# A change to a kernel

A Trainium2 kernel in raw Bass. Each change is traced through the code before it is run; then its result is given, and at the end why.

## The inputs

The reference program's inputs, by name, type and shape:

~~~text
x: float32 [2048, 64]
adj: int32 [2048, 2048]
L0_gnn_W: float32 [64, 64]
L0_gnn_a: float32 [128, 1]
L1_gnn_w_k: float32 [64, 8]
L1_gnn_w_q: float32 [64, 8]
L2_gnn_W: float32 [64, 64]
L2_gnn_a: float32 [128, 1]
L3_gnn_W: float32 [64, 64]
L3_gnn_a: float32 [128, 1]
~~~

## The kernel

This version passes the check below. Parts that the changes do not touch are left out, as marked.

~~~python
from contextlib import ExitStack
import concourse.bass as bass
from concourse import mybir
ALU = mybir.AluOpType
# ... lines 5 to 10 stand in the diff
    PART = 128
    F = 64
    N = x_in.shape[1] // F * PART
    NT = N // PART
    GT = 4
    NG = NT // GT
    GW = GT * PART
    FV = F + 1
    E = 8
    NL = 3
    LW = 2 * F + 2
    STACK = 9 * E
# ... lines 23 to 31 stand in the diff
        def sem(name):
            return ctx.enter_context(nc.semaphore(name))
        adj = sb("adj", [PART, NG, NT, GW], U8)
        prob = sb("prob", [PART, NG, NT, GW], F32)
        x = sb("x", [PART, NT, F], F32)
        y = sb("y", [PART, NT, F], F32)
        val = sb("val", [PART, 2, NT, FV], F32)
        wts = sb("wts", [F, NL * LW + 2 * E], F32)
        a_rep = [prob[0:F, 0, al, 0:PART + 2] for al in range(NL)]
        w_src = sb("w_src", [F, NL, PART], F32)
        w_ext = sb("w_ext", [F, NL, F + 2], F32)
# ... lines 43 to 67 stand in the diff
        q_stack = y[:, :, :].bitcast(BF16)[:, :, 0:STACKM]
        mx = sb("mx", [PART, 3, NT], F32)
# ... lines 70 to 76 stand in the diff
            return slice(g * GT, (g + 1) * GT)
        SLOT = [0, 1, 0]
        x_loaded = sem("x_loaded")
        w_loaded = sem("w_loaded")
        adj_loaded = [sem(f"adj_loaded{n}") for n in range(NG * 4)]
        stored = sem("stored")
        zeroed = sem("zeroed")
        ident_ready = sem("ident_ready")
        consts_ready = sem("consts_ready")
        arep_ready = sem("arep_ready")
        wa_done = sem("wa_done")
# ... lines 88 to 94 stand in the diff
        dmax_one = sem("dmax_one")
        dmax_spread = sem("dmax_spread")
        dmax_ready = sem("dmax_ready")
        shift_ready = sem("shift_ready")
        tr_done = sem("tr_done")
        xT_ready = sem("xT_ready")
        wh_done = sem("wh_done")
        src_done = sem("src_done")
        d_ready = sem("d_ready")
        relu_ready = sem("relu_ready")
        r_ready = sem("r_ready")
        b_ready = sem("b_ready")
# ... lines 107 to 112 stand in the diff
        neg_ready = sem("neg_ready")
        e_ready = sem("e_ready")
        y0_ready = sem("y0_ready")
        y_ready = sem("y_ready")
# ... lines 117 to 125 stand in the diff
        kq_step = sem("kq_step")
# ... lines 127 to 142 stand in the diff
            if layer == 0:
                return 2 * g
            if layer == "h":
                return 2 * g + 1
            return 2 * NG + (layer - 1) * NG + g
        def turn_at(al, g):
            return {0: 0, "h": 1, 1: 2, 2: 3}[al] * NG + g
        LAYER = [0, 2, 3]
        TERM = [1.0, 0.5, 0.0, 1.0 / 6.0]
        block = ctx.enter_context(nc.Block())
        @block.sync
        def _(sp):
            sp.dma_start(x[:, :, :], x_in.rearrange("p (t f) -> p t f", f=F)).then_inc(x_loaded, 16)
            sp.dma_start(wts[:, :], weights_in).then_inc(w_loaded, 16)
            for g in range(NG):
                sp.wait_ge(x_ready, 3 * NG + g + 1)
                sp.dma_start(out[:, g * GT * F:(g + 1) * GT * F],
                             x[:, tiles(g), :].rearrange("p t f -> p (t f)")).then_inc(stored, 16)
            sp.wait_ge(stored, 16 * NG)
        def norm_pool(pool, i, is_h):
            b = i % 2
            pool.wait_ge(mv_ready, i + 1)
            if is_h:
# ... lines 166 to 179 stand in the diff
            for g in range(NG):
                for c in range(4):
                    pool.dma_start(adj[:, g, 4 * c:4 * c + 4, :],
                                   adj_in[g, :, 4 * c * GW:(4 * c + 4) * GW].rearrange("p (t i) -> p t i", i=GW),
                                   max_dma_last_dim=8192).then_inc(adj_loaded[4 * g + c], 16)
                    if g == 0 and c == 0:
# ... lines 186 to 191 stand in the diff
            for layer in range(1, 4):
                for g in range(NG):
# ... lines 194 to 200 stand in the diff
            act.wait_ge(d_ready, k + 1)
            act.activation(b_col[:, al % 2, tiles(g)], d_col[:, tiles(g)], ACT.Exp, bias=shift[:, al, 2:3],
                           scale=1.0 - slopes[al]).then_inc(b_ready, 1)
            act.activation(val[:, SLOT[al], tiles(g), F], d_col[:, tiles(g)], ACT.Exp, bias=shift[:, al, 3:4],
                           scale=slopes[al]).then_inc(weight_ready, 1)
        def row_act(act, al, g):
            k = al * NG + g
            act.wait_ge(src_done, k + 1)
            act.activation(r_row[:, g, :], psum[:, SRC, :], ACT.Relu, bias=shift[:, al, 1:2],
                           scale=1.0 - slopes[al]).then_inc(relu_ready, 1)
            act.wait_ge(relu_ready, k + 1)
            act.activation(r_row[:, g, :], r_row[:, g, :], ACT.Exp, scale=-1.0).then_inc(r_ready, 1)
        def elu_act(act, al, g):
            k = al * NG + g
            act.wait_ge(h_ready, k + 1)
# ... lines 216 to 232 stand in the diff
                    act.wait_ge(stackT_done, 2 * g + which + 1)
                    act.activation(dst[0:STACKM, g, :], turned_stack(which), ACT.Copy).then_inc(stackT_ready, 1)
            for g in range(NG):
                act.wait_ge(mT_done, g + 1)
# ... lines 237 to 247 stand in the diff
        def _(act):
# ... lines 249 to 269 stand in the diff
                    layer1_act(act)
# ... lines 271 to 280 stand in the diff
                    dve.wait_ge(adj_loaded[4 * g + jt // 4], 16)
            dve.scalar_tensor_tensor(out=prob[:, g, jt, :], in0=r_row[:, g, :], scalar=b_col[:, al % 2, jt:jt + 1],
                                     in1=adj[:, g, jt, :], op0=ALU.max, op1=ALU.mult).then_inc(p_ready, 1)
        def elu_dve(dve, al, g, step):
            k = al * NG + g
            b = k % 2
            a = acc(g)
            if step == 0:
                dve.wait_ge(acc_done, k + 1)
                dve.reciprocal(rinv[:, tiles(g)], a[:, :, F]).then_inc(rinv_ready, 1)
            if step == 1:
                dve.wait_ge(rinv_ready, k + 1)
                dve.tensor_tensor(h[:, b], a[:, :, 0:F], rinv[:, tiles(g)].unsqueeze(2).to_broadcast([PART, GT, F]),
                                  ALU.mult).then_inc(h_ready, 1)
            if step == 2:
                dve.wait_ge(h_ready, k + 1)
                dve.scalar_tensor_tensor(out=y[:, tiles(g), :], in0=h[:, b], scalar=0.0, in1=x[:, tiles(g), :],
                                         op0=ALU.max, op1=ALU.add).then_inc(y0_ready, 1)
            if step == 3:
                dve.wait_ge(e_ready, k + 1)
                dve.wait_ge(y0_ready, k + 1)
                dve.scalar_tensor_tensor(out=y[:, tiles(g), :], in0=e[:, b], scalar=-1.0, in1=y[:, tiles(g), :],
                                         op0=ALU.add, op1=ALU.add).then_inc(y_ready, 1)
        def norm_dve(dve, i, g, step, src, dst, given, count, done):
            b = i % 2
            if step == 0:
                dve.wait_ge(given, count)
                for q in range(GT):
                    last = dve.bn_stats(stats[:, b, q, :], src[:, g * GT + q, 0:F])
                last.then_inc(stats_ready, 1)
            if step == 1:
                dve.wait_ge(stats_ready, i + 1)
                for q in range(GT):
                    last = dve.bn_aggr(mv[:, b, q, :], stats[:, b, q, :])
# ... lines 315 to 323 stand in the diff
            norm_dve(dve, norm_at(layer, g), g, step, y, x, y_ready, layer * NG + g + 1, x_ready)
        def d_dve(dve, al, g):
            dve.wait_ge(wh_done, al * NG + g + 1)
            dve.tensor_copy(d_col[:, tiles(g)], wh(g if al == 0 else WH)[:, :, F + 1]).then_inc(d_ready, 1)
        def values_dve(dve, al, g):
            dve.wait_ge(weight_ready, al * NG + g + 1)
# ... lines 330 to 335 stand in the diff
            n = 6 * g
            dve.tensor_copy(kq[:, 0], src).then_inc(kq_step, 1)
            for a in range(3):
                n += 1
                dve.wait_ge(kq_step, n)
                dve.tensor_copy(kq_part[:, a], kq[:, a]).then_inc(kq_step, 1)
                if a < 2:
                    n += 1
                    dve.wait_ge(kq_step, n)
                    dve.tensor_tensor(kq[:, a + 1], kq[:, a], kq_part[:, a], ALU.subtract).then_inc(kq_step, 1)
            dve.wait_ge(kq_step, n + 1)
            ks = k_stack[:, tiles(g), 0:STACK].rearrange("p t (a c e) -> p t a c e", a=3, c=3)
            qs = q_stack[:, tiles(g), 0:STACK].rearrange("p t (a c e) -> p t a c e", a=3, c=3)
            for a in range(3):
                dve.tensor_copy(ks[:, :, a, :, :], kq_part[:, a, :, 0:E].unsqueeze(2).to_broadcast([PART, GT, 3, E]))
                last = dve.tensor_copy(qs[:, :, :, a, :],
                                       kq_part[:, a, :, E:2 * E].unsqueeze(2).to_broadcast([PART, GT, 3, E]))
# ... lines 353 to 394 stand in the diff
                dve.tensor_copy(k_stack[:, :, STACK + a], mx[:, a, :]).then_inc(m_step, 1)
                if a < 2:
# ... lines 397 to 410 stand in the diff
                    product_dve(dve, n, g)
                    if n == 3:
                        for step in range(3):
                            layer_norm_dve(dve, 1, g, step)
                        d_dve(dve, 1, g)
                        values_dve(dve, 1, g)
        @block.vector
# ... lines 418 to 427 stand in the diff
                o = al * LW + 2 * F
                dve.tensor_copy(w_ext[:, al, 0:F], wts[:, al * LW:al * LW + F])
                dve.tensor_copy(a_rep[al][:, 0:PART], wts[:, o:o + 1].to_broadcast([F, PART]))
                last = dve.tensor_copy(a_rep[al][:, PART:PART + 2], wts[:, o:o + 2])
            last.then_inc(arep_ready, 1)
            dve.wait_ge(wa_done, 1)
            for al in range(NL):
                wa = psum[0:F, 5 + al, 0:PART + 2]
                dve.tensor_copy(w_src[:, al, :], wa[:, 0:PART])
                last = dve.tensor_copy(w_ext[:, al, F:F + 2], wa[:, PART:PART + 2])
            last.then_inc(wcopy_ready, 1)
# ... lines 439 to 445 stand in the diff
            dve.tensor_reduce(dmax[:, :], d_col[:, :], AX_X, ALU.max).then_inc(dmax_part, 1)
            dve.wait_ge(dmax_turned, 1)
            dve.tensor_reduce(dmax1[:, :], psum[0:1, MISC, 0:PART], AX_X, ALU.max).then_inc(dmax_one, 1)
            dve.wait_ge(dmax_spread, 1)
            dve.tensor_copy(shift[:, 0, 0:1], psum[:, MISC, 384:385]).then_inc(dmax_ready, 1)
            dve.wait_ge(dmax_ready, 1)
            for al in range(NL):
                if al == 1:
                    dve.wait_ge(bound_ready, 1)
                c = shift[:, al, 0:1]
                dve.tensor_scalar(shift[:, al, 1:2], c, 1.0 - slopes[al], None, ALU.mult).then_inc(shift_ready, 1)
                dve.tensor_scalar(shift[:, al, 2:3], c, slopes[al] - 1.0, None, ALU.mult).then_inc(shift_ready, 1)
                dve.tensor_scalar(shift[:, al, 3:4], c, -slopes[al], None, ALU.mult).then_inc(shift_ready, 1)
            for g in range(NG):
                values_dve(dve, 0, g)
            for al in range(NL):
                for g in range(NG):
                    for jt in range(NT):
# ... lines 464 to 468 left out
                if al != 1:
                    for jt in range(NT):
# ... lines 471 to 473 left out
        def turn_pe(pe, n, src, g, given, count):
            pe.wait_ge(given, count)
            if n > 0:
                pe.wait_ge(xT_ready, n)
            for q in range(GT):
                last = pe.transpose(psum[0:F, TR, q * PART:(q + 1) * PART], src[:, g * GT + q, 0:F], ident[:, :])
            last.then_inc(tr_done, 1)
        def wh_pe(pe, al, g):
            k = al * NG + g
            pe.wait_ge(xT_ready, turn_at(al, g) + 1)
# ... lines 484 to 505 stand in the diff
            if al == 1:
# ... lines 507 to 533 stand in the diff
            return last
        def layer1_pe(pe):
            for g in range(NG):
                pe.wait_ge(stacks_ready, g + 1)
                if g == 0:
                    pe.wait_ge(relu_ready, NG)
                for which, stack in ((0, k_stack), (1, q_stack)):
                    if g > 0:
# ... lines 542 to 600 stand in the diff
            src_pe(pe, al, g)
        @block.tensor
        def _(pe):
            pe.wait_ge(arep_ready, 1)
            pe.wait_ge(w_loaded, 16)
            for al in range(NL):
                last = pe.matmul(psum[0:F, 5 + al, 0:PART + 2], wts[:, al * LW + F:al * LW + 2 * F], a_rep[al],
                                 start=True, stop=True)
            last.then_inc(wa_done, 1)
            pe.wait_ge(ident_ready, 1)
            pe.wait_ge(x_loaded, 16)
            pe.wait_ge(wcopy_ready, 1)
            for g in range(NG):
                turn_pe(pe, turn_at(0, g), x, g, x_loaded, 16)
                wh_pe(pe, 0, g)
            pe.wait_ge(wsq_ready, 1)
# ... lines 617 to 623 stand in the diff
            for g in range(NG):
                src_pe(pe, 0, g)
            for al in range(NL):
                for g in range(NG):
                    group_sums_pe(pe, al, g)
                if al == 0:
                    group_pe(pe, 0, NG - 1)
                    layer1_pe(pe)
def kernel(x, adj, L0_gnn_W, L0_gnn_a, L1_gnn_w_k, L1_gnn_w_q, L2_gnn_W, L2_gnn_a, L3_gnn_W, L3_gnn_a):
    import numpy as np
    import concourse.bacc as bacc
# ... lines 635 to 637 left out
    part, group = 128, 512
    x_rows = np.ascontiguousarray(np.asarray(x).reshape(n // part, part, f).transpose(1, 0, 2)).reshape(part, -1)
    adj_t = np.ascontiguousarray(np.asarray(adj).T.reshape(n // part, part, n // group, group).transpose(2, 1, 0, 3))
    adj_t = adj_t.reshape(n // group, part, -1)
    columns = []
    for w, a in ((L0_gnn_W, L0_gnn_a), (L2_gnn_W, L2_gnn_a), (L3_gnn_W, L3_gnn_a)):
# ... lines 644 to 650 stand in the diff
    out = nc.dram_tensor("out_rows", x_rows.shape, _mybir.dt.float32, kind="ExternalOutput").ap()
    graph_layers(nc, *args, out, slopes=(0.2, 0.2, 0.01))
    got = run_bass_kernel_spmd(nc, [arrays], core_ids=[0]).results[0]["out_rows"]
    return np.ascontiguousarray(np.asarray(got).reshape(part, n // part, f).transpose(1, 0, 2)).reshape(n, f)
~~~

## The check

Each version is built for the chip and then run in the instruction-level simulator with its race detector on. The run must end, and the outputs must be finite and agree with the reference within bounds. A version can fail by a data race, a semaphore race, a deadlock, NaN or inf, wrong values, a read of memory that it has not written, or a refusal by the build. The simulator fills memory that was never written with NaN and refuses most reads of bytes that still belong to an earlier tile.

## Change 1, to the kernel above

~~~diff
--- before.py
+++ after.py
@@ -5,6 +5,8 @@
 ACT = mybir.ActivationFunctionType
 F32 = mybir.dt.float32
 BF16 = mybir.dt.bfloat16
+F16 = mybir.dt.float16
+F8 = mybir.dt.float8e4
 U8 = mybir.dt.uint8
 AX_X = mybir.AxisListType.X
 def graph_layers(nc, x_in, adj_in, weights_in, out, slopes):
@@ -23,9 +25,12 @@
     STACKM = STACK + 3
     SCORE_SCALE = 1.0 / float(E) ** 0.5
     LN_EPS = 1e-5
-    NORM_SCALE = 2.0 ** 40
-    LN_BOUND = 2.0801
-    HALF_LN_SCALE = 0.5 * 40 * 0.6931471805599453
+    LENGTH_BOUND = float(F) ** 0.5 * 1.001
+    HALF = F * 2
+    VP = 2 * FV
+    PART_SCALE = 2.0 ** 12
+    LN_PART_SCALE = 12 * 0.6931471805599453
+    HIDE = 2.0 ** 40
     with ExitStack() as ctx:
         def sb(name, shape, dt):
             return ctx.enter_context(nc.sbuf_tensor(name, shape, dt))
@@ -43,25 +48,32 @@
         w_dst2 = sb("w_dst2", [F, NL], F32)
         ident = sb("ident", [PART, PART], F32)
         identb = sb("identb", [PART, PART], BF16)
+        hide = sb("hide", [PART, PART], BF16)
         ones = sb("ones", [F, PART], F32)
-        cst = sb("cst", [PART, 4], F32)
-        xT = sb("xT", [F, NG, GW], F32)
+        cst = sb("cst", [PART, 2], F32)
+        powers = sb("powers", [PART, 2, GT], F32)
+        xT = sb("xT", [PART, NG, GW], F32)
+        sumsT = sb("sumsT", [FV, 2, GW], F32)
         r_row = sb("r_row", [PART, NG, GW], F32)
         stackT = r_row[:, :, :].rearrange("p g i -> p (g i)").bitcast(BF16).rearrange("p (w g i) -> p w g i", w=2, g=NG)
         kT, qT = stackT[0:STACKM, 0], stackT[0:STACKM, 1]
+        prob16 = prob[:, :, :, :].bitcast(F16).rearrange("p g t (a i) -> p g t a i", a=2)
+        val16 = val[:, :, :, :].bitcast(F16)
+        hidden = adj[:, :, :, :].bitcast(F8)
+        row_max = xT
         d_col = sb("d_col", [PART, NT], F32)
         b_col = sb("b_col", [PART, 2, NT], F32)
         dmax = sb("dmax", [PART, 1], F32)
         dmax1 = sb("dmax1", [1, 1], F32)
         shift = sb("shift", [PART, NL, 4], F32)
-        ln_norm = sb("ln_norm", [PART, NL], F32)
+        w_norm = sb("w_norm", [PART, NL], F32)
+        w_norm2 = sb("w_norm2", [PART, NL], F32)
         rinv = sb("rinv", [PART, NT], F32)
         h = sb("h", [PART, 2, GT, F], F32)
         e = sb("e", [PART, 2, GT, F], F32)
         stats = sb("stats", [PART, 2, GT, 6], F32)
         mv = sb("mv", [PART, 2, GT, 2], F32)
-        v, lnv, r0, sq, vsq, corr, rstd = (sb(n, [PART, 2, GT], F32) for n in
-                                           ("v", "lnv", "r0", "sq", "vsq", "corr", "rstd"))
+        v, rstd = (sb(n, [PART, 2, GT], F32) for n in ("v", "rstd"))
         kq = sb("kq", [PART, 3, GT, 2 * E], F32)
         kq_part = sb("kq_part", [PART, 3, GT, 2 * E], BF16)
         k_stack = sb("k_stack", [PART, NT, STACKM], BF16)
@@ -70,7 +82,11 @@
         psum = ctx.enter_context(nc.psum_tensor("psum", [PART, 8, 512], F32))
         TR, SRC, WH, MISC = 4, 5, 6, 7
         def acc(b):
-            return psum[:, b, 0:GT * FV].rearrange("p (t f) -> p t f", f=FV)
+            return psum[:, 2 + b % 2, 0:GT * FV].rearrange("p (t f) -> p t f", f=FV)
+        def first_sums(q):
+            return psum[:, q // 2, (q % 2) * VP:(q % 2) * VP + HALF + 1]
+        def product_sums(k, q):
+            return psum[:, k % 2, q * HALF:(q + 1) * HALF]
         def wh(b):
             return psum[:, b, 0:GT * (F + 2)].rearrange("p (t f) -> p t f", f=F + 2)
         def tiles(g):
@@ -88,7 +104,7 @@
         wcopy_ready = sem("wcopy_ready")
         wsq_ready = sem("wsq_ready")
         wnorm_done = sem("wnorm_done")
-        lnnorm_ready = sem("lnnorm_ready")
+        wnorm_ready = sem("wnorm_ready")
         bound_ready = sem("bound_ready")
         dmax_part = sem("dmax_part")
         dmax_turned = sem("dmax_turned")
@@ -107,6 +123,8 @@
         weight_ready = sem("weight_ready")
         val_ready = sem("val_ready")
         p_ready = sem("p_ready")
+        sums_done = sem("sums_done")
+        sumsT_ready = sem("sumsT_ready")
         acc_done = sem("acc_done")
         rinv_ready = sem("rinv_ready")
         h_ready = sem("h_ready")
@@ -117,9 +135,7 @@
         stats_ready = sem("stats_ready")
         mv_ready = sem("mv_ready")
         v_ready = sem("v_ready")
-        lnv_ready = sem("lnv_ready")
-        r0_ready = sem("r0_ready")
-        newton = sem("newton")
+        rstd_ready = sem("rstd_ready")
         x_ready = sem("x_ready")
         hn_ready = sem("hn_ready")
         kq_done = sem("kq_done")
@@ -127,16 +143,24 @@
         stacks_ready = sem("stacks_ready")
         stackT_done = sem("stackT_done")
         stackT_ready = sem("stackT_ready")
+        parts_step = sem("parts_step")
+        hidden_ready = sem("hidden_ready")
+        adj_back = sem("adj_back")
         max_scores = sem("max_scores")
+        rowmax_ready = sem("rowmax_ready")
+        rowmax_turned = sem("rowmax_turned")
         mx_ready = sem("mx_ready")
         m_step = sem("m_step")
         mT_done = sem("mT_done")
         mT_ready = sem("mT_ready")
         scores_done = sem("scores_done")
         exp_done = sem("exp_done")
+        first_part = sem("first_part")
         pa_ready = sem("pa_ready")
         va_done = sem("va_done")
-        va_rinv = sem("va_rinv")
+        va_read = sem("va_read")
+        rows_ready = sem("rows_ready")
+        va_part = sem("va_part")
         va_ready = sem("va_ready")
         res_ready = sem("res_ready")
         def norm_at(layer, g):
@@ -166,14 +190,8 @@
                 pool.tensor_scalar(v[:, b, :], mv[:, b, :, 1], float(F), 1e-24, ALU.mult, ALU.max).then_inc(v_ready, 1)
             else:
                 pool.tensor_scalar(v[:, b, :], mv[:, b, :, 1], LN_EPS, None, ALU.add).then_inc(v_ready, 1)
-            pool.wait_ge(r0_ready, i + 1)
-            pool.tensor_tensor(sq[:, b, :], r0[:, b, :], r0[:, b, :], ALU.mult).then_inc(newton, 1)
-            pool.wait_ge(newton, 4 * i + 1)
-            pool.tensor_tensor(vsq[:, b, :], sq[:, b, :], v[:, b, :], ALU.mult).then_inc(newton, 1)
-            pool.wait_ge(newton, 4 * i + 2)
-            pool.tensor_scalar(corr[:, b, :], vsq[:, b, :], -0.5, 1.5, ALU.mult, ALU.add).then_inc(newton, 1)
-            pool.wait_ge(newton, 4 * i + 3)
-            pool.tensor_tensor(rstd[:, b, :], corr[:, b, :], r0[:, b, :], ALU.mult).then_inc(newton, 1)
+            pool.wait_ge(v_ready, i + 1)
+            pool.tensor_tensor(rstd[:, b, :], v[:, b, :], powers[:, 0, :], ALU.pow).then_inc(rstd_ready, 1)
         @block.gpsimd
         def _(pool):
             pool.memset(ident[:, :], 0.0).then_inc(zeroed, 1)
@@ -186,6 +204,10 @@
                         pool.wait_ge(zeroed, 1)
                         pool.affine_select(out=ident[:, :], in_=ident[:, :], compare_op=ALU.not_equal, fill=1.0,
                                            base=0, pattern=[[-1, PART]], channel_multiplier=1).then_inc(ident_ready, 1)
+            pool.wait_ge(wnorm_ready, 1)
+            pool.tensor_tensor(w_norm2[:, 1:NL], w_norm[:, 1:NL], powers[:, 1, 0:NL - 1], ALU.pow).then_inc(wnorm_ready, 1)
+            pool.wait_ge(wnorm_ready, 2)
+            pool.tensor_scalar(shift[:, 1:NL, 0], w_norm2[:, 1:NL], LENGTH_BOUND, 1e-6, ALU.mult, ALU.add).then_inc(bound_ready, 1)
             for g in range(NG):
                 norm_pool(pool, norm_at(0, g), False)
                 norm_pool(pool, norm_at("h", g), True)
@@ -194,7 +216,7 @@
                     norm_pool(pool, norm_at(layer, g), False)
         def turned_act(act, n, g):
             act.wait_ge(tr_done, n + 1)
-            act.activation(xT[:, g, :], psum[0:F, TR, :], ACT.Copy).then_inc(xT_ready, 1)
+            act.activation(xT[0:F, g, :], psum[0:F, TR, :], ACT.Copy).then_inc(xT_ready, 1)
         def weights_act(act, al, g):
             k = al * NG + g
             act.wait_ge(shift_ready, 3 * (al + 1))
@@ -216,17 +238,24 @@
             act.activation(e[:, k % 2], h[:, k % 2], ACT.Relu, scale=-1.0).then_inc(neg_ready, 1)
             act.wait_ge(neg_ready, k + 1)
             act.activation(e[:, k % 2], e[:, k % 2], ACT.Exp, scale=-1.0).then_inc(e_ready, 1)
-        def norm_act(act, i, is_h):
-            b = i % 2
-            act.wait_ge(v_ready, i + 1)
-            act.activation(lnv[:, b, :], v[:, b, :], ACT.Ln, scale=NORM_SCALE if is_h else 1.0).then_inc(lnv_ready, 1)
-            act.wait_ge(lnv_ready, i + 1)
-            act.activation(r0[:, b, :], lnv[:, b, :], ACT.Exp, scale=-0.5,
-                           bias=cst[:, 1:2] if is_h else cst[:, 0:1]).then_inc(r0_ready, 1)
         def next_inputs_act(act, al, g):
             turned_act(act, turn_at(al, g), g)
             weights_act(act, al, g)
             row_act(act, al, g)
+        def hide_act(act, g):
+            act.wait_ge(p_ready, (g + 1) * NT)
+            for c in range(4):
+                t = slice(4 * c, 4 * c + 4)
+                act.activation(hidden[:, g, t, :], adj[:, g, t, :], ACT.Copy, bias=-1.0, saturate=False).then_inc(hidden_ready, 1)
+        def show_act(act, g):
+            for c in range(4):
+                t = slice(4 * c, 4 * c + 4)
+                act.activation(adj[:, g, t, :], hidden[:, g, t, :], ACT.Copy, bias=1.0).then_inc(adj_back, 1)
+        def sums_act(act, k):
+            act.wait_ge(sums_done, k + 1)
+            if k > 1:
+                act.wait_ge(acc_done, k - 1)
+            act.activation(sumsT[:, k % 2, :], psum[0:FV, k % 2, :], ACT.Copy).then_inc(sumsT_ready, 1)
         def layer1_act(act):
             for g in range(NG):
                 for which, dst in ((0, kT), (1, qT)):
@@ -237,11 +266,21 @@
                 act.activation(kT[0:STACKM, g, :], turned_stack(g % 2), ACT.Copy).then_inc(mT_ready, 1)
             for n in range(NG * NT // 2):
                 act.wait_ge(scores_done, n + 1)
-                pair = psum[:, 2 + 2 * (n % 3):4 + 2 * (n % 3), :]
-                act.activation(pair, pair, ACT.Exp, scale=SCORE_SCALE).then_inc(exp_done, 1)
-            for g in range(NG):
-                norm_act(act, norm_at(1, g), False)
+                act.activation(pair(n), pair(n), ACT.Exp, scale=SCORE_SCALE, bias=cst[:, 1:2]).then_inc(exp_done, 1)
+                if part_by_act(n):
+                    act.wait_ge(exp_done, n + 1)
+                    act.activation(attention(n)[:, :, 0, :], pair(n), ACT.Copy).then_inc(first_part, 1)
+            for g in range(NG):
+                show_act(act, g)
+            for g in range(NG):
                 next_inputs_act(act, 1, g)
+        def pair(n):
+            return psum[:, 2 + 2 * (n % 3):4 + 2 * (n % 3), :]
+        def attention(n):
+            g, c = divmod(n, NT // 2)
+            return prob16[:, g, 2 * c:2 * c + 2]
+        def part_by_act(n):
+            return n % 4 != 3
         def turned_stack(which):
             return psum[0:STACKM, [SRC, MISC][which], :].bitcast(BF16)[:, 0:GW]
         @block.scalar
@@ -249,21 +288,17 @@
             act.wait_ge(consts_ready, 1)
             for g in range(NG):
                 turned_act(act, turn_at(0, g), g)
-            act.wait_ge(wnorm_done, 1)
-            act.activation(ln_norm[:, 1:NL], psum[:, MISC, 256:256 + NL - 1], ACT.Ln, bias=cst[:, 2:3]).then_inc(lnnorm_ready, 1)
-            act.wait_ge(lnnorm_ready, 1)
-            act.activation(shift[:, 1:NL, 0], ln_norm[:, 1:NL], ACT.Exp, scale=0.5, bias=cst[:, 3:4]).then_inc(bound_ready, 1)
             for g in range(NG):
                 weights_act(act, 0, g)
             for g in range(NG):
                 row_act(act, 0, g)
             for al in range(NL):
                 for g in range(NG):
+                    sums_act(act, al * NG + g)
                     elu_act(act, al, g)
-                    norm_act(act, norm_at(LAYER[al], g), False)
                     if al == 0:
-                        norm_act(act, norm_at("h", g), True)
                         turned_act(act, turn_at("h", g), g)
+                        hide_act(act, g)
                     if al == 1:
                         next_inputs_act(act, 2, g)
                 if al == 0:
@@ -271,10 +306,12 @@
         def block_dve(dve, al, g, jt):
             if jt == 0:
                 dve.wait_ge(r_ready, al * NG + g + 1)
+                if al > 0:
+                    dve.wait_ge(adj_back, 4 * (g + 1))
                 if al == 1:
                     dve.wait_ge(va_done, 3 * NG + g + 1)
                 if al == 2:
-                    dve.wait_ge(acc_done, NG + g + 1)
+                    dve.wait_ge(sums_done, NG + g + 1)
             if jt % GT == 0:
                 dve.wait_ge(b_ready, al * NG + jt // GT + 1)
                 if al == 0:
@@ -315,9 +352,9 @@
                 last.then_inc(mv_ready, 1)
             if step == 2:
                 dve.wait_ge(mv_ready, i + 1)
-                dve.wait_ge(newton, 4 * (i + 1))
+                dve.wait_ge(rstd_ready, i + 1)
                 for q in range(GT):
-                    last = dve.tensor_scalar(dst[:, g * GT + q, 0:F], src[:, g * GT + q, 0:F], mv[:, b, q, 0:1],
+                    last = dve.tensor_scalar(dst[:, g * GT + q, :], src[:, g * GT + q, 0:F], mv[:, b, q, 0:1],
                                              rstd[:, b, q:q + 1], ALU.subtract, ALU.mult)
                 last.then_inc(done, 1)
         def layer_norm_dve(dve, layer, g, step):
@@ -330,6 +367,14 @@
             v_g = val[:, SLOT[al], tiles(g), :]
             dve.tensor_tensor(v_g[:, :, 0:F], wh(g if al == 0 else WH)[:, :, 0:F],
                               v_g[:, :, F:F + 1].to_broadcast([PART, GT, F]), ALU.mult).then_inc(val_ready, 1)
+        def split_rows_dve(dve, g):
+            dve.wait_ge(hn_ready, g + 1)
+            rows = y[:, tiles(g), :]
+            v16 = val16[:, 1, tiles(g), :]
+            dve.tensor_scalar(v16[:, :, 0:F], rows, PART_SCALE, None, ALU.mult).then_inc(parts_step, 1)
+            dve.wait_ge(parts_step, 2 * g + 1)
+            dve.scalar_tensor_tensor(out=v16[:, :, F:HALF], in0=rows, scalar=PART_SCALE, in1=v16[:, :, 0:F],
+                                     op0=ALU.mult, op1=ALU.subtract).then_inc(parts_step, 1)
         def keys_dve(dve, g):
             src = psum[:, WH, 0:GT * 2 * E].rearrange("p (t f) -> p t f", f=2 * E)
             dve.wait_ge(kq_done, g + 1)
@@ -353,42 +398,66 @@
             last = dve.memset(q_stack[:, tiles(g), STACK:STACKM], 1.0)
             last.then_inc(stacks_ready, 1)
         def group_step_dve(dve, al, g, jt):
-            if jt < 4:
-                elu_dve(dve, al, g, jt)
-            if jt in (4, 5, 8):
-                layer_norm_dve(dve, LAYER[al], g, {4: 0, 5: 1, 8: 2}[jt])
-            if al == 0 and jt in (9, 10, 13):
-                norm_dve(dve, norm_at("h", g), g, {9: 0, 10: 1, 13: 2}[jt], x, val[:, 1], x_ready, g + 1, hn_ready)
+            if 2 <= jt < 6:
+                elu_dve(dve, al, g, jt - 2)
+            if jt in (6, 7, 10):
+                layer_norm_dve(dve, LAYER[al], g, {6: 0, 7: 1, 10: 2}[jt])
+            if al == 0 and jt in (11, 12, 14):
+                norm_dve(dve, norm_at("h", g), g, {11: 0, 12: 1, 14: 2}[jt], x, y, x_ready, g + 1, hn_ready)
             if al == 0 and jt == 15:
+                split_rows_dve(dve, g)
                 keys_dve(dve, g)
-            if al == 1 and jt == 10:
+            if al == 1 and jt == 11:
                 d_dve(dve, 2, g)
-            if al == 1 and jt == 11:
+            if al == 1 and jt == 12:
                 values_dve(dve, 2, g)
         def product_dve(dve, n, g):
             k = n * NG + g
-            a = acc(k % 2)
-            dst = val[:, n % 2, tiles(g), 0:F]
+            b = k % 2
+            rows = h[:, b]
+            v16 = val16[:, n % 2, tiles(g), :]
             dve.wait_ge(va_done, k + 1)
             if n == 0:
-                dve.reciprocal(rinv[:, tiles(g)], a[:, :, F]).then_inc(va_rinv, 1)
-                dve.wait_ge(va_rinv, g + 1)
-            dve.tensor_tensor(dst, a[:, :, 0:F], rinv[:, tiles(g)].unsqueeze(2).to_broadcast([PART, GT, F]),
-                              ALU.mult).then_inc(va_ready, 1)
+                for c in range(2):
+                    sums = psum[:, c, 0:2 * VP].rearrange("p (t f) -> p t f", f=VP)
+                    dve.reciprocal(rinv[:, g * GT + 2 * c:g * GT + 2 * c + 2], sums[:, :, HALF])
+                    last = dve.tensor_reduce(e[:, b, 2 * c:2 * c + 2, :], sums[:, :, 0:HALF].rearrange("p t (a f) -> p t f a", a=2),
+                                             AX_X, ALU.add)
+            else:
+                last = dve.tensor_reduce(e[:, b], psum[:, b, :].rearrange("p (t a f) -> p t f a", t=GT, a=2), AX_X, ALU.add)
+            last.then_inc(va_read, 1)
+            dve.wait_ge(va_read, k + 1)
+            dve.tensor_tensor(rows, e[:, b], rinv[:, tiles(g)].unsqueeze(2).to_broadcast([PART, GT, F]),
+                              ALU.mult).then_inc(rows_ready, 1)
+            dve.wait_ge(rows_ready, k + 1)
+            if n < 3:
+                dve.tensor_copy(v16[:, :, 0:F], rows).then_inc(va_part, 1)
+                dve.wait_ge(va_part, k + 1)
+                dve.tensor_tensor(v16[:, :, F:HALF], rows, v16[:, :, 0:F], ALU.subtract).then_inc(va_ready, 1)
             if n == 2:
                 return
             before = x if n == 0 else y
-            dve.wait_ge(va_ready, k + 1)
             if n > 0:
                 dve.wait_ge(res_ready, (NG if n == 3 else 0) + g + 1)
-            dve.scalar_tensor_tensor(out=y[:, tiles(g), :], in0=dst, scalar=TERM[n], in1=before[:, tiles(g), :],
-                                     op0=ALU.mult, op1=ALU.add).then_inc(y_ready if n == 3 else res_ready, 1)
+            dve.scalar_tensor_tensor(out=y[:, tiles(g), :], in0=rows, scalar=TERM[n] / PART_SCALE,
+                                     in1=before[:, tiles(g), :], op0=ALU.mult,
+                                     op1=ALU.add).then_inc(y_ready if n == 3 else res_ready, 1)
         def layer1_dve(dve):
-            for i in range(NT):
-                dve.wait_ge(max_scores, i + 1)
-                dve.tensor_reduce(mx[:, 0, i:i + 1], psum[:, 4 * (i % 2):4 * (i % 2) + 4, :], mybir.AxisListType.XY,
+            for n in range(NT * 2):
+                jt, half = divmod(n, 2)
+                scores = psum[:, 2 * (n % 4):2 * (n % 4) + 2, :]
+                run = row_max[:, 2 * half:2 * half + 2, :]
+                dve.wait_ge(max_scores, n + 1)
+                if jt == 0:
+                    dve.tensor_copy(run, scores).then_inc(rowmax_ready, 1)
+                else:
+                    dve.wait_ge(rowmax_ready, n - 1)
+                    dve.tensor_tensor(run, scores, run, ALU.max).then_inc(rowmax_ready, 1)
+            for g in range(NG):
+                dve.wait_ge(rowmax_turned, g + 1)
+                dve.tensor_reduce(mx[:, 0, tiles(g)], psum[:, g, :].rearrange("p (t j) -> p t j", j=PART), AX_X,
                                   ALU.max, negate=True).then_inc(mx_ready, 1)
-            dve.wait_ge(mx_ready, NT)
+            dve.wait_ge(mx_ready, NG)
             for a in range(3):
                 if a:
                     dve.wait_ge(m_step, 2 * a)
@@ -397,14 +466,16 @@
                     dve.wait_ge(m_step, 2 * a + 1)
                     dve.tensor_tensor(mx[:, a + 1, :], mx[:, a, :], k_stack[:, :, STACK + a],
                                       ALU.subtract).then_inc(m_step, 1)
-            for g in range(NG):
-                for c in range(NT // 2):
-                    n = g * NT // 2 + c
+            for n in range(NG * NT // 2):
+                g, c = divmod(n, NT // 2)
+                to = attention(n)
+                if not part_by_act(n):
                     dve.wait_ge(exp_done, n + 1)
-                    dve.tensor_tensor(prob[:, g, 2 * c:2 * c + 2, :], psum[:, 2 + 2 * (n % 3):4 + 2 * (n % 3), :],
-                                      adj[:, g, 2 * c:2 * c + 2, :], ALU.mult).then_inc(pa_ready, 1)
-                    if g > 0 and c == 3:
-                        product_dve(dve, 0, g - 1)
+                    dve.tensor_copy(to[:, :, 0, :], pair(n)).then_inc(first_part, 1)
+                dve.wait_ge(first_part, n + 1)
+                dve.tensor_tensor(to[:, :, 1, :], pair(n), to[:, :, 0, :], ALU.subtract).then_inc(pa_ready, 1)
+                if g > 0 and c == 2:
+                    product_dve(dve, 0, g - 1)
             product_dve(dve, 0, NG - 1)
             for n in range(1, 4):
                 for g in range(NG):
@@ -418,10 +489,10 @@
         def _(dve):
             dve.memset(ones[:, :], 1.0)
             dve.memset(cst[:, 0:1], 0.0)
-            dve.memset(cst[:, 1:2], HALF_LN_SCALE)
-            dve.memset(cst[:, 2:3], 1e-12)
-            dve.memset(cst[:, 3:4], LN_BOUND)
-            dve.memset(val[:, 1, :, F:FV], 1.0)
+            dve.memset(cst[:, 1:2], LN_PART_SCALE)
+            dve.memset(powers[:, 0, :], -0.5)
+            dve.memset(powers[:, 1, :], 0.5)
+            dve.memset(val16[:, 1, :, HALF:HALF + 1], 1.0)
             dve.memset(k_stack[:, :, STACK:STACKM], 0.0).then_inc(consts_ready, 1)
             dve.wait_ge(w_loaded, 16)
             for al in range(NL):
@@ -439,7 +510,10 @@
             dve.wait_ge(wcopy_ready, 1)
             dve.tensor_tensor(w_dst2[:, :], w_ext[:, :, F + 1], w_ext[:, :, F + 1], ALU.mult).then_inc(wsq_ready, 1)
             dve.wait_ge(ident_ready, 1)
+            dve.tensor_scalar(hide[:, :], ident[:, :], HIDE, None, ALU.mult)
             dve.tensor_copy(identb[:, :], ident[:, :]).then_inc(consts_ready, 1)
+            dve.wait_ge(wnorm_done, 1)
+            dve.tensor_copy(w_norm[:, 1:NL], psum[:, MISC, 256:256 + NL - 1]).then_inc(wnorm_ready, 1)
             for g in range(NG):
                 d_dve(dve, 0, g)
             dve.wait_ge(d_ready, NG)
@@ -484,22 +558,22 @@
             if al > 0 and g > 0:
                 pe.wait_ge(val_ready, k)
             for q in range(GT):
-                last = pe.matmul(wh(g if al == 0 else WH)[:, q, :], xT[:, g, q * PART:(q + 1) * PART], w_ext[:, al, :],
+                last = pe.matmul(wh(g if al == 0 else WH)[:, q, :], xT[0:F, g, q * PART:(q + 1) * PART], w_ext[:, al, :],
                                  start=(q == 0), stop=(q == GT - 1), skip_group_check=True)
             last.then_inc(wh_done, 1)
         def src_pe(pe, al, g):
             k = al * NG + g
             if k > 0:
                 pe.wait_ge(relu_ready, k)
-            pe.matmul(psum[:, SRC, :], w_src[:, al, :], xT[:, g, :], start=True, stop=True).then_inc(src_done, 1)
+            pe.matmul(psum[:, SRC, :], w_src[:, al, :], xT[0:F, g, :], start=True, stop=True).then_inc(src_done, 1)
         def group_pe(pe, al, g):
             if al == 0:
-                turn_pe(pe, turn_at("h", g), val[:, 1], g, hn_ready, g + 1)
+                turn_pe(pe, turn_at("h", g), y, g, hn_ready, g + 1)
                 pe.wait_ge(xT_ready, turn_at("h", g) + 1)
                 if g > 0:
                     pe.wait_ge(stacks_ready, g)
                 for q in range(GT):
-                    last = pe.matmul(psum[:, WH, q * 2 * E:(q + 1) * 2 * E], xT[:, g, q * PART:(q + 1) * PART],
+                    last = pe.matmul(psum[:, WH, q * 2 * E:(q + 1) * 2 * E], xT[0:F, g, q * PART:(q + 1) * PART],
                                      wts[:, NL * LW:NL * LW + 2 * E], start=(q == 0), stop=(q == GT - 1),
                                      skip_group_check=True)
                 last.then_inc(kq_done, 1)
@@ -507,27 +581,37 @@
                 turn_pe(pe, turn_at(2, g), x, g, x_ready, 2 * NG + g + 1)
                 wh_pe(pe, 2, g)
                 src_pe(pe, 2, g)
+        def turn_back_pe(pe, k):
+            pe.wait_ge(sumsT_ready, k + 1)
+            if k > 1:
+                pe.wait_ge(h_ready, k - 1)
+            for q in range(GT):
+                last = pe.transpose(acc(k)[:, q, :], sumsT[:, k % 2, q * PART:(q + 1) * PART], ident[0:FV, 0:FV])
+            last.then_inc(acc_done, 1)
         def group_sums_pe(pe, al, g):
+            k = al * NG + g
             for jt in range(NT):
-                pe.wait_ge(p_ready, (al * NG + g) * NT + jt + 1)
+                pe.wait_ge(p_ready, k * NT + jt + 1)
                 if jt % GT == 0:
                     pe.wait_ge(val_ready, al * NG + jt // GT + 1)
                 if jt == 0 and al == 0:
                     pe.wait_ge(val_ready, NG)
                 if jt == 0 and al == 1:
-                    pe.wait_ge(va_ready, 4 * NG)
-                if jt == 0 and al == 2:
-                    pe.wait_ge(h_ready, NG + g + 1)
-                for q in range(GT):
-                    last = pe.matmul(acc(g)[:, q, :], prob[:, g, jt, q * PART:(q + 1) * PART], val[:, SLOT[al], jt, :],
-                                     start=(jt == 0 and q == 0), stop=(jt == NT - 1 and q == GT - 1),
-                                     skip_group_check=True)
-                if jt == (13 if al == 0 else 8):
+                    pe.wait_ge(va_read, 4 * NG)
+                if jt == 0 and k > 1:
+                    pe.wait_ge(sumsT_ready, k - 1)
+                last = pe.matmul(psum[0:FV, k % 2, :], val[:, SLOT[al], jt, :], prob[:, g, jt, :],
+                                 start=(jt == 0), stop=(jt == NT - 1))
+                if jt == 1 and (g > 0 or al == 2):
+                    turn_back_pe(pe, k - 1)
+                if jt == (14 if al == 0 else 10):
                     if g > 0:
                         group_pe(pe, al, g - 1)
                     elif al == 2:
                         group_pe(pe, 1, NG - 1)
-            last.then_inc(acc_done, 1)
+            last.then_inc(sums_done, 1)
+            if g == NG - 1 and al != 1:
+                turn_back_pe(pe, k)
         def turn_stack_pe(pe, which, g, stack):
             for q in range(GT):
                 last = pe.transpose(turned_stack(which)[:, q * PART:(q + 1) * PART], stack[:, g * GT + q, :], identb[:, :])
@@ -542,59 +626,69 @@
                         pe.wait_ge(stackT_ready, 2 * g - 1 + which)
                     turn_stack_pe(pe, which, g, stack).then_inc(stackT_done, 1)
             pe.wait_ge(stackT_ready, 2 * NG)
-            for i in range(NT):
-                if i == 0:
+            pe.wait_ge(hidden_ready, 4 * NG)
+            for n in range(NT * 2):
+                jt, half = divmod(n, 2)
+                if n == 0:
                     pe.wait_ge(h_ready, NG)
-                if i > 1:
-                    pe.wait_ge(mx_ready, i - 1)
-                for c in range(NG):
-                    last = pe.matmul(psum[:, 4 * (i % 2) + c, :], kT[0:STACK, i // GT, (i % GT) * PART:(i % GT + 1) * PART],
-                                     qT[0:STACK, c, :], start=True, stop=True)
+                if n > 3:
+                    pe.wait_ge(rowmax_ready, n - 3)
+                for a in range(2):
+                    last = scores_pe(pe, psum[:, 2 * (n % 4) + a, :], jt, 2 * half + a, STACK)
                 last.then_inc(max_scores, 1)
+            pe.wait_ge(rowmax_ready, 2 * NT)
+            for g in range(NG):
+                for q in range(GT):
+                    last = pe.transpose(psum[:, g, q * PART:(q + 1) * PART], row_max[:, g, q * PART:(q + 1) * PART],
+                                        ident[:, :])
+                last.then_inc(rowmax_turned, 1)
             for g in range(NG):
                 pe.wait_ge(m_step, 5)
                 if g > 1:
                     pe.wait_ge(mT_ready, g - 1)
                 turn_stack_pe(pe, g % 2, g, k_stack).then_inc(mT_done, 1)
             pe.wait_ge(mT_ready, NG)
-            for g in range(NG):
-                for c in range(NT // 2 + 2):
-                    if c < NT // 2:
-                        n = g * NT // 2 + c
-                        if n > 2:
-                            pe.wait_ge(pa_ready, n - 2)
-                        for a in range(2):
-                            jt = 2 * c + a
-                            last = pe.matmul(psum[:, 2 + 2 * (n % 3) + a, :],
-                                             qT[:, jt // GT, (jt % GT) * PART:(jt % GT + 1) * PART], kT[:, g, :],
-                                             start=True, stop=True)
-                        last.then_inc(scores_done, 1)
-                    if c >= 2:
-                        pe.wait_ge(pa_ready, g * NT // 2 + c - 1)
-                        if c == 2 and g > 1:
-                            pe.wait_ge(va_ready, g - 1)
-                        for a in range(2):
-                            jt = 2 * (c - 2) + a
-                            for q in range(GT):
-                                last = pe.matmul(acc(g % 2)[:, q, :], prob[:, g, jt, q * PART:(q + 1) * PART],
-                                                 val[:, 1, jt, :], start=(jt == 0 and q == 0),
-                                                 stop=(jt == NT - 1 and q == GT - 1), skip_group_check=True)
-                last.then_inc(va_done, 1)
+            pairs = NT // 2
+            for n in range(NG * pairs + 2):
+                if n < NG * pairs:
+                    if n > 2:
+                        pe.wait_ge(pa_ready, n - 2)
+                    for a in range(2):
+                        last = scores_pe(pe, psum[:, 2 + 2 * (n % 3) + a, :], 2 * (n % pairs) + a, n // pairs, STACKM)
+                    last.then_inc(scores_done, 1)
+                if n >= 2:
+                    g, c = divmod(n - 2, pairs)
+                    pe.wait_ge(pa_ready, n - 1)
+                    if c == 0 and g > 0:
+                        pe.wait_ge(va_read, g)
+                    for jt in (2 * c, 2 * c + 1):
+                        for q in range(GT):
+                            for a in range(2):
+                                last = pe.matmul(first_sums(q), prob16[:, g, jt, a, q * PART:(q + 1) * PART],
+                                                 val16[:, 1, jt, 0:HALF + 1], start=(jt == 0 and q % 2 == 0 and a == 0),
+                                                 stop=(jt == NT - 1 and a == 1), skip_group_check=True)
+                    if c == pairs - 1:
+                        last.then_inc(va_done, 1)
             for n in range(1, 4):
                 for g in range(NG):
                     k = n * NG + g
-                    pe.wait_ge(va_ready, k - 1)
+                    pe.wait_ge(va_read, max(k - 1, NG))
                     for q in range(GT):
                         for jt in range(NT):
                             if g == 0 and q == 0 and jt % GT == 0:
                                 pe.wait_ge(va_ready, (n - 1) * NG + jt // GT + 1)
-                            last = pe.matmul(acc(k % 2)[:, q, 0:F], prob[:, g, jt, q * PART:(q + 1) * PART],
-                                             val[:, (n + 1) % 2, jt, 0:F], start=(jt == 0 and q == 0),
-                                             stop=(jt == NT - 1 and q == GT - 1), skip_group_check=True)
+                            for a in range(2):
+                                last = pe.matmul(product_sums(k, q), prob16[:, g, jt, a, q * PART:(q + 1) * PART],
+                                                 val16[:, (n + 1) % 2, jt, 0:HALF], start=(q == 0 and jt == 0 and a == 0),
+                                                 stop=(jt == NT - 1 and a == 1), skip_group_check=True)
                     last.then_inc(va_done, 1)
                     if n == 3 and g > 0:
                         inputs_pe(pe, 1, g - 1)
             inputs_pe(pe, 1, NG - 1)
+        def scores_pe(pe, to, jt, g, rows):
+            pe.matmul(to, hide[:, :], hidden[:, g, jt, :], start=True, stop=False)
+            return pe.matmul(to, qT[0:rows, jt // GT, (jt % GT) * PART:(jt % GT + 1) * PART], kT[0:rows, g, :],
+                             start=False, stop=True)
         def inputs_pe(pe, al, g):
             turn_pe(pe, turn_at(al, g), x, g, x_ready, NG * (LAYER[al] - 1) + g + 1)
             wh_pe(pe, al, g)
@@ -617,7 +711,7 @@
             pe.wait_ge(consts_ready, 1)
             pe.matmul(psum[:, MISC, 256:256 + NL - 1], ones[:, :], w_dst2[:, 1:NL], start=True, stop=True).then_inc(wnorm_done, 1)
             pe.wait_ge(dmax_part, 1)
-            pe.wait_ge(lnnorm_ready, 1)
+            pe.wait_ge(wnorm_ready, 1)
             pe.transpose(psum[0:1, MISC, 0:PART], dmax[:, :], ident[:, :]).then_inc(dmax_turned, 1)
             pe.wait_ge(dmax_one, 1)
             pe.matmul(psum[:, MISC, 384:385], ones[0:1, :], dmax1[:, :], start=True, stop=True).then_inc(dmax_spread, 1)
@@ -644,7 +738,7 @@
         w, a = np.asarray(w), np.asarray(a)
         columns += [w, w.T, a.reshape(2, f).T]
     weights = np.ascontiguousarray(np.concatenate(columns + [np.asarray(L1_gnn_w_k), np.asarray(L1_gnn_w_q)], axis=1))
-    nc = bacc.Bacc("TRN2", target_bir_lowering=False, num_devices=1)
+    nc = bacc.Bacc("TRN2", target_bir_lowering=False, num_devices=1, dynamic_dma_scratch_size=4096)
     arrays = {"x_rows": x_rows, "adj_t": adj_t, "weights": weights}
     args = [nc.dram_tensor(name, a.shape, _mybir.dt.from_np(a.dtype), kind="ExternalInput").ap()
             for name, a in arrays.items()]
~~~

### Trace

1. Hunks, in order.
   - Dtypes F16 and F8; constants PART_SCALE, HALF, VP, HIDE.
   - Buffers `hide`, `powers`, `sumsT`; `xT` on 128 partitions; views `prob16`, `val16`, `hidden` (fp8 over `adj`), `row_max` (over `xT`).
   - `acc` moves to banks 2-3; `first_sums` and `product_sums` use banks 0-1.
   - About a dozen semaphores added, among them `first_part`, `va_read`, `adj_back`; `newton`, `lnv_ready`, `r0_ready` removed.
   - Pool computes rstd and the bounds with `ALU.pow`; ACT loses `norm_act`, gains `hide_act`, `show_act`, `sums_act`.
   - Normalised rows go to `y`, then are split into fp16 halves by `split_rows_dve`; group sums are transposed and turned back.
   - `product_dve`, the row maximum and the attention loop are rewritten; the DMA scratch becomes 4096.

2. Space. Large buffers: adj 32768, prob 131072, x and y 8192, val 8320, wts 1624, w_src/w_ext/w_dst2 2340, ident/identb/hide/ones 1536, xT 8192, sumsT 4096, r_row 8192, h and e 4096, kq and kq_part 1152, k_stack 2400, about 900 of small tensors. The total is near 214.9 KB against 229376 - 4096 = 225280 bytes. It fits.

3. Does `wnorm_ready`, raised by two engines, confuse its waits? DVE raises it to 1 after copying `psum[:, MISC, 256:...]`. Pool does `pool.wait_ge(wnorm_ready, 1)` before its own increment, so the first is always DVE's. `powers` was set by earlier DVE memsets, before that increment. Closed.

4. Does `y` as the home of normalised rows collide with `q_stack`, which views the same bytes? For tile group g, `split_rows_dve` reads y and then `keys_dve` writes `qs`, on DVE after `dve.wait_ge(kq_done, g + 1)`. PE's transposes of y precede the key matmuls that raise `kq_done`. The split's last increment is on an earlier op of the same DVE queue, which only reads these y bytes. Closed for PE by `kq_done`; for DVE it is a read followed by a write, and between them `keys_dve` waits on `kq_step`, raised by DVE ops that come after the split.

5. Group sums. k=0 writes `psum[0:FV, 0, :]`, k=1 bank 1, and k=2 waits `sumsT_ready` 1. `turn_back_pe(pe, k - 1)` at jt=1 raises `acc_done`; DVE consumes at jt=2, so DVE has already supplied blocks 0 and 1. `turn_back_pe` for k=2 waits `h_ready` 1, after DVE read bank 2 for k=0. At the al=1 to al=2 join, k=7 is turned back at al=2, g=0, jt=1, where DVE's step for group 3 runs. `group_pe(pe, 1, 3)` follows at jt=10, DVE's `d_dve` at jt=11, and block 12 needs `b_ready` 12, now obtainable. No cycle.

6. `hidden` over `adj`: `hide_act` waits `p_ready` (g+1)*16, after the last layer-0 read. PE waits `hidden_ready` 16. `show_act` runs after ACT has waited for all 32 `scores_done`, so PE has read `hidden`. Later blocks wait `adj_back` 4*(g+1). Values 0 and 1 become -1 and 0 and back again. The masked score is -2^40. Closed. For a bf16 stationary operand with an fp8 moving one the Trainium skill does not say.

7. Row maximum: n=4 reuses banks 0-1 after `rowmax_ready` 1, the copy of n=0. DVE at n=2 waits 1 for the run of n=0, both halves lag two. Transposes into banks 0-3 wait for 32, all updates. `row_max` bytes are first written by `tensor_copy` at jt=0, after PE's queued reads of xT. Closed.

8. Attention loop. PE: `pe.wait_ge(pa_ready, n - 2)` for n>2, banks 2+2*(n%3). ACT: exp, then `if part_by_act(n)` a copy with `.then_inc(first_part, 1)`. DVE: for n%4==3, `dve.tensor_copy(to[:, :, 0, :], pair(n)).then_inc(first_part, 1)`; then always `dve.wait_ge(first_part, n + 1)` and the subtract. Can the count n+1 be reached without pair n's own copy?

9. By hand.
   - n=0,1,2: ACT raises `first_part` to 1, 2, 3. DVE subtracts each, raising `pa_ready`.
   - n=3: ACT only exponentiates, raising `exp_done` to 4, and goes on to n=4. Nothing on ACT waits for DVE's copy of pair 3.
   - n=4: PE's scores need `pa_ready` 2, met once DVE has finished pair 1. Their banks are 4-5, freed by pair 1. So scores, exp and ACT's copy of pair 4 can all proceed while DVE is at pair 2 or 3. ACT's increment takes `first_part` to 4.
   - n=5 needs only `pa_ready` 3, so ACT can add one more before pair 3's subtract.

10. DVE at n=3 issues its copy, then `dve.wait_ge(first_part, 4)`. That wait is meant for its own copy's increment, yet ACT's increment for n=4 meets it equally. No line orders the two: ACT's n=4 path depends on pair 1's subtract, not on pair 3. If ACT's arrives first, the subtract reads `to[:, :, 0, :]` before DVE's copy has completed. The Trainium skill states that DVE's drain does not make a same-engine read after write safe without a semaphore, so queue order does not rescue it.

11. Does a later position repair it? At n=7, ACT's copy of n=8 needs `pa_ready` 6 for scores 8, that is pair 5 subtracted, so the same pattern recurs for every n%4==3 with a successor in range. It is structural: one counter, two engines, unordered increments.

12. Products. n=0 writes `val16` slot 0, n=1 reads it and writes slot 1, n=2 reads 1 and writes 0, n=3 reads 0. Each waits `va_ready` in blocks, and writers wait `va_done` past the previous reader. The scale cancels through `TERM[n] / PART_SCALE`. In `first_sums` only the even q starts a bank, and the odd q finds clear bits, as the skill's idiom allows. `va_read` guards banks 0-1. Sound.

13. Ranking. No deadlock or space refusal is found; operand legality for mixed dtypes remains a small unknown. The firm finding is `first_part`: increments by ACT (pair 4) and DVE (pair 3) are unordered, and the wait for 4 can be met by either. The consequence would be an unordered read of the fp16 half, but the root that a detector meets is the ambiguous wait. A semaphore race is forecast.

Verdict before the run: it fails with a semaphore race (chance of passing: 8 in 100).

### Result

The version failed with a semaphore race.

~~~text
SemaphoreRace: Activation (I-308) increments semaphore 178:first_part from 4 to 5 and is not ordered after DVE (I-1102)'s wait for it >= 4, which can be met by DVE (I-1100) (incremented it to 4) and also by this update: on hardware the wait may pass after either.
~~~

## Trying a fix

Step 10 found this fault. `first_part` is raised by both engines: I-1102 is DVE's wait for pair 3, I-1100 its own copy, and I-308 likely ACT's copy of pair 4. Each engine needs its own counter, with waits counting only that engine's copies.

~~~diff
--- before.py
+++ after.py
@@ -157,4 +157,5 @@
         exp_done = sem("exp_done")
         first_part = sem("first_part")
+        first_part_dve = sem("first_part_dve")
         pa_ready = sem("pa_ready")
         va_done = sem("va_done")
@@ -472,6 +473,8 @@
                 if not part_by_act(n):
                     dve.wait_ge(exp_done, n + 1)
-                    dve.tensor_copy(to[:, :, 0, :], pair(n)).then_inc(first_part, 1)
-                dve.wait_ge(first_part, n + 1)
+                    dve.tensor_copy(to[:, :, 0, :], pair(n)).then_inc(first_part_dve, 1)
+                    dve.wait_ge(first_part_dve, (n + 1) // 4)
+                else:
+                    dve.wait_ge(first_part, n + 1 - (n + 1) // 4)
                 dve.tensor_tensor(to[:, :, 1, :], pair(n), to[:, :, 0, :], ALU.subtract).then_inc(pa_ready, 1)
                 if g > 0 and c == 2:
~~~

Each counter now has one writer, whose increments come in order. For pair 3 DVE waits for its own count 1; for pair 4 it waits for ACT's count 4, from pairs 0, 1, 2 and 4; for pair 30, for 24. No wait asks for more than has been issued, so no deadlock is expected. One semaphore is added. The remaining risk is a later fault hidden by the stop, such as mixed operand types, `ALU.pow` or the numeric bounds. Chance of passing: 86 in 100.

The patched version passed the check.

The pass confirms that separate counts cure the race: `first_part` is raised by ACT alone, `first_part_dve` by DVE alone, and no version was run on a chip. ACT may still copy pair 4 before pair 3 is subtracted, so the patch gives up no overlap and no part of the change. The printed lines show no other place to mend. The new order of the waits was tested only in simulation.

## Why change 1 failed

In the message the count of 4 is made of ACT's increments for pairs 0 to 2 and DVE's for pair 3, so I-308, which takes it to 5, is ACT's copy of pair 4. The rule behind the message: an increment that a wait did not count, and that could also meet it, races unless it is ordered after the wait or after the increments that the wait counted. One writer's increments in order satisfy this. Where a second engine raises the same counter, something must order each of its increments that a wait does not count and that could meet it; here nothing orders ACT's increment for pair 4 after DVE's increment for pair 3 or after DVE's wait.

Before the change each pair had one DVE multiply, which waited for `exp_done`, a count raised by ACT alone.

A chip could be harmed (not run): the subtract may read `to[:, :, 0, :]` before DVE's copy lands.

The trace in hindsight. No claim in steps 8 to 10 needs correcting, and they decided the case. Recounted, scores 4 use banks 4-5 and wait for `pa_ready` 2; scores 8 wait for 6, as steps 9 and 11 have it. The space sum in step 2 recounts to about 214,868 bytes, under 225,280.

Step 5 rests partly on the left-out lines that call `group_step_dve`, so its claim that DVE has supplied blocks 0 and 1 before the jt=2 step is not shown by the print. The doubt in steps 6 and 13 over a bf16 stationary operand with an fp8 moving one is settled for the build and the simulator, since the patched version keeps those lines and passes; for the chip it is not settled.

To carry over. When work on successive items is shared between two engines that raise one semaphore, check whether the other engine's increment for a later item can meet a wait meant for this item's; if it is ordered neither after that wait nor after the increments that the wait counted, the count proves nothing about this item.
